# A change to a kernel

A Trainium2 kernel in raw Bass. Each change is traced through the code before it is run; then its result is given, and at the end why.

## The inputs

From the reference program:

~~~python
kernel_name = 'mk_decoder_preln_d1_seqx_r8_e352e4'
~~~

The reference program's inputs, by name, type and shape:

~~~text
x: float32 [64, 64, 128]
ctx_1024: float32 [64, 64, 128]
L0_attn_Wq: float32 [128, 128]
L0_attn_bq: float32 [128]
L0_attn_Wk: float32 [128, 128]
L0_attn_bk: float32 [128]
L0_attn_Wv: float32 [128, 128]
L0_attn_bv: float32 [128]
L0_attn_Wo: float32 [128, 128]
L0_attn_bo: float32 [128]
L0_attn_rel_key: float32 [256, 8]
L0_xattn_Wq: float32 [128, 128]
L0_xattn_bq: float32 [128]
L0_xattn_Wk: float32 [128, 128]
L0_xattn_bk: float32 [128]
L0_xattn_Wv: float32 [128, 128]
L0_xattn_bv: float32 [128]
L0_xattn_Wo: float32 [128, 128]
L0_xattn_bo: float32 [128]
L0_ffn_Wg: float32 [8, 128]
L0_ffn_bg: float32 [8]
L0_ffn_W1: float32 [8, 64, 128]
L0_ffn_W2: float32 [8, 128, 64]
~~~

## The kernel

This version passes the check below. Parts that the changes do not touch are left out, as marked.

~~~python
import concourse.bass as bass
import concourse.mybir as mybir
from concourse.alu_op_type import AluOpType as ALU
F32 = mybir.dt.float32
BF16 = mybir.dt.bfloat16
U32 = mybir.dt.uint32
ACT = mybir.ActivationFunctionType
AX = mybir.AxisListType
B, S, D = 64, 64, 128
H, HD = 16, 8
HP = H // 2
NPAIR = B // 2
CP = 4
NCH = NPAIR // CP
CT = CP * 128
HALF = CT // 2
SC = H * S
E, R = 8, 64
NC4 = E * R // 128
TOPK = 2
LORA = 2.0
EPS = 1e-5
NEG = -1.0e30
NSPLIT = 3
NPROD = 6
RUNS = ((0, 3, 0), (3, 2, 1), (5, 1, 2))
KROWS = 64 + NPROD * HD
VW = 18
def build(nc, x_in, ctx_in, w, out):
    from contextlib import ExitStack
    ctx = ExitStack()
    with ctx:
        def sb(name, shape, dt=F32):
            return ctx.enter_context(nc.sbuf_tensor(name, shape, dt))
        def sem(name):
            return ctx.enter_context(nc.semaphore(name))
        X = sb("X", [128, NPAIR, D])
# ... lines 38 to 60 left out
        V = sb("V", [128, NPAIR * 2, HP, VW])
# ... lines 62 to 67 left out
        qk = sb("qk", [128, 2, CT])
        qkr = sb("qkr", [128, 2, CT])
        parts = sb("parts", [128, 2, 2, NSPLIT, CT], BF16)
        relst = sb("relst", [128, 2, SC])
        relsh = sb("relsh", [128, 4, SC])
        cx = relst[:, 0, :].rearrange("p (s q d) -> p s q d", s=2, d=D)
        cxT = relst[:, 1, :].rearrange("p (s c) -> p s c", s=2)
        SS = sb("SS", [128, 2, H, S])
# ... lines 76 to 78 left out
        P = sb("P", [128, 2, SC])
        PT = sb("PT", [128, 2, SC])
# ... lines 81 to 99 left out
        partD = nc.dram_tensor("parts_scratch", [2, NCH, 2, NSPLIT, 2, HD, H, HALF], BF16, kind="Internal")
        PART = 2 * 128 * HALF
        relD = nc.dram_tensor("rel_scratch", [NPAIR, 128, SC], F32, kind="Internal")
        ps = ctx.enter_context(nc.psum_tensor("ps", [128, 8, 512], F32))
# ... lines 104 to 111 left out
        s_bo = sem("s_bo")
        s_xb = sem("s_xb")
        s_selb = sem("s_selb")
        s_ms = sem("s_ms")
# ... lines 116 to 120 left out
        s_rstd = sem("s_rstd")
        s_xn = sem("s_xn")
        s_xtp = sem("s_xtp")
        s_xnT = sem("s_xnT")
# ... lines 125 to 129 left out
        s_r = sem("s_r")
        s_p2 = sem("s_p2")
        s_q3 = sem("s_q3")
        s_k3 = sem("s_k3")
        s_pw = [sem(f"s_pw{h}") for h in range(2)]
# ... lines 135 to 172 left out
        def wait(eng, s, n):
            if isinstance(n, int) and n <= 0:
                return
            eng.wait_ge(s, n)
        def chunks(eng, body):
            for h in range(2):
                body(h, h, 0)
            with eng.Fori(1, NCH // 2) as i:
                for h in range(2):
                    body(i * 2 + h, h, i)
        def pipe(eng, body):
            body((0, 0, 0), None)
            body((1, 1, 0), (0, 0, 0))
            with eng.Fori(1, NCH // 2) as i:
                body((i * 2, 0, i), (i * 2 - 1, 1, i - 1))
                body((i * 2 + 1, 1, i), (i * 2, 0, i))
            body(None, (NCH - 1, 1, NCH // 2 - 1))
        def steps(eng, body, last):
            for u in range(8):
                body(u, u, 0)
            with eng.Fori(1, NPAIR // 8) as i:
                for u in range(8):
                    body(i * 8 + u, u, i)
            for u in range(last):
                body(NPAIR + u, u, None)
        def live(t, u, i, lag):
            if i is None:
                return u - lag < 0
            return not isinstance(t, int) or t >= lag
        def slot2(u):
            return u % 2
        RELBANK = ((6, 7), (1, 5))
        block = ctx.enter_context(nc.Block())
        @block.sync
        def _(sp):
# ... lines 208 to 211 left out
            sp.dma_start(brow[:, :, :], w["brow"]).then_inc(s_w1, 16)
            sp.dma_start(relrep[:, :], bass.AP(w["rel"].tensor, 0, [[S, HD], [0, H], [1, S]])).then_inc(s_rel, 16)
            sp.dma_start(X[:, CP:NPAIR, :], xv[:, CP:NPAIR, :]).then_inc(s_xr, 16)
            sp.dma_start(wall[:, 1, :, :], w["W"][1]).then_inc(s_w2, 16)
# ... lines 216 to 221 left out
            for a in (1, 2):
                n0 = (a - 1) * NCH
                def load_stack(c, h):
                    wait(sp, s_qk, (c - 1) * CP + (a - 1) * NPAIR)
                    base = ((a - 1) * NCH + c) * 2 * NSPLIT * PART
                    for par in range(2):
                        for m0, nm, part in RUNS:
                            rows = slice(64 * par + m0 * HD, 64 * par + (m0 + nm) * HD)
                            first = base + part * PART + par * PART // 2
                            sp.dma_start(Qst[rows, h, :, par, :],
                                         bass.AP(partD, first, [[0, nm], [H * HALF, HD], [1, H * HALF]])
                                         ).then_inc(s_st[h], 16)
                            first = base + NSPLIT * PART + par * PART // 2
                            sp.dma_start(Kst[rows, h, :, :],
                                         bass.AP(partD, first, [[PART, nm], [H * HALF, HD], [1, H * HALF]])
                                         ).then_inc(s_st[h], 16)
                def load_rel(t, k):
                    wait(sp, s_add, t - 3)
                    src = bass.AP(relD, t * 128 * SC + (S - 1), [[64 * SC, 2], [SC - 1, 64], [1, SC]])
                    sp.dma_start(relsh[:, k, :], src).then_inc(s_rl[k], 16)
                def project(lead, follow):
                    if lead and a == 2:
                        c, h, k = lead
                        wait(sp, s_ctp, c - 1)
                        sp.dma_start(cx[:, h, :, :], ctxv[:, bass.ds(c * CP, CP), :]).then_inc(s_ctx[h], 16)
                    if not follow:
                        return
                    c, h, k = follow
                    wait(sp, s_q3, c + 1 + n0)
                    wait(sp, s_k3, c + 1 + n0)
                    for z in range(2):
                        sp.dma_start(
                            bass.AP(partD, (((a - 1) * NCH + c) * 2 + z) * NSPLIT * PART,
                                    [[HALF, 128], [128 * HALF, NSPLIT * 2], [1, HALF]]),
                            parts[:, h, z, :, :].rearrange("p s (b c) -> p (s b) c", b=2)).then_inc(s_pw[h], 16)
                    if a == 1:
                        for r in range(CP):
                            t = c * CP + r
                            wait(sp, s_re0, t + 1)
                            wait(sp, s_re1, t + 1)
                            sp.dma_start(bass.AP(relD, t * 128 * SC, [[SC, 128], [1, SC]]),
                                         relst[:, r % 2, :]).then_inc(s_rw[r % 2], 16)
                    if isinstance(c, int) and c == 0:
                        if a == 1:
                            sp.wait_ge(s_sz, 2)
                        sp.wait_ge(s_pw[h], 32 * (n0 // 2 + 1))
                        load_stack(c, h)
                        if a == 1:
                            for q in range(2):
                                sp.wait_ge(s_rw[q], 32)
                            for r in range(CP):
                                load_rel(r, r)
                pipe(sp, project)
                for h in range(2):
                    sp.wait_ge(s_pw[h], 32 * (NCH // 2) * a)
                load_stack(1, 1)
                if a == 1:
                    for h in range(2):
                        sp.wait_ge(s_rw[h], 16 * (NPAIR // 2))
                def attend(c, h):
                    if a == 1:
                        for r in range(CP):
                            load_rel((c + 1) * CP + r, r)
                    load_stack(c + 2, h)
                with sp.Fori(0, NCH // 2 - 1) as i:
                    for h in range(2):
                        attend(i * 2 + h, h)
                if a == 1:
                    for r in range(CP):
                        load_rel((NCH - 1) * CP + r, r)
            def store(c, h, i):
                wait(sp, s_y, c + 1)
                outv = out.rearrange("(q b) s d -> (b s) q d", b=2)
                sp.dma_start(outv[:, bass.ds(c * CP, CP), :], yst[:, h, :, :]).then_inc(s_out[h], 16)
            chunks(sp, store)
            for h in range(2):
                sp.wait_ge(s_out[h], 16 * (NCH // 2))
        @block.gpsimd
        def _(pool):
            g = nc.gpsimd
            g.memset(ident[:, :], 0.0).then_inc(s_ms, 1)
            g.memset(maskneg[:, :], 0.0).then_inc(s_ms, 1)
            g.memset(ones[:, :], 1.0).then_inc(s_ms, 1)
            g.memset(nhalf[:, :], -0.5).then_inc(s_ms, 1)
            g.memset(ecst[:, :], 2.718281828459045).then_inc(s_ms, 1)
            g.iota(iota8[:, :], pattern=[[1, E]], base=0, channel_multiplier=0,
                   allow_small_or_imprecise_dtypes=True).then_inc(s_ms, 1)
            pool.wait_ge(s_ms, 6)
            g.affine_select(out=ident[:, :], in_=ident[:, :], compare_op=ALU.not_equal, fill=1.0,
                            base=0, pattern=[[-1, 128]], channel_multiplier=1).then_inc(s_cst, 1)
            for par in range(2):
                pool.wait_ge(s_cst, 1 + par)
                v = maskneg[par * 64:par * 64 + 64, :]
                g.affine_select(out=v, in_=v, compare_op=ALU.is_ge, fill=NEG, base=0,
                                pattern=[[-1, S]], channel_multiplier=1).then_inc(s_cst, 1)
            pool.wait_ge(s_cst, 3)
            g.tensor_copy(identb[:, :], ident[:, :]).then_inc(s_cst, 1)
            def power(n):
                wait(pool, s_stat, n + 1)
                g.tensor_tensor(rstd[:, :], veps[:, :], nhalf[:, :], ALU.pow).then_inc(s_rstd, 1)
            for a in (1, 2):
                n0 = (a - 1) * NCH
                def project(lead, follow):
                    if lead:
                        c, h, k = lead
                        power(c + n0)
                        if a == 1 and isinstance(c, int) and c == 0:
                            g.memset(Qst[:, :, :, :, :].rearrange("p a b c d -> p (a b c d)").bitcast(F32),
                                     0.0).then_inc(s_sz, 1)
                            g.memset(Kst[:, :, :, :].rearrange("p a b c -> p (a b c)").bitcast(F32),
                                     0.0).then_inc(s_sz, 1)
                    if follow:
                        c, h, k = follow
                        wait(pool, s_qf, 2 * (c + n0 + 1))
                        wait(pool, s_q3, c + n0)
                        g.tensor_tensor(qkr[:, 0, :], qk[:, 0, :], parts[:, h, 0, 0, :],
                                        ALU.subtract).then_inc(s_r, 1)
                        wait(pool, s_p2, c + n0 + 1)
                        g.tensor_tensor(parts[:, h, 0, 2, :], qkr[:, 0, :], parts[:, h, 0, 1, :],
                                        ALU.subtract).then_inc(s_q3, 1)
                    if lead:
                        c, h, k = lead
                        wait(pool, s_xn, c + n0 + 1)
                        if a == 1 and isinstance(c, int) and c == 0:
                            pool.wait_ge(s_bo, 1)
                        xs = X[:, bass.ds(c * CP, CP), :]
                        g.tensor_tensor(xs, xs, borep[:, a - 1:a, :].broadcast_to([128, CP, D]),
                                        ALU.add).then_inc(s_xb, 1)
                pipe(pool, project)
                if a == 1:
                    def attend(t, u, i):
                        wait(pool, s_mx, t + 1)
                        v = SS[:, slot2(u), :, :]
                        g.tensor_tensor(v, v, negm[:, slot2(u), :].unsqueeze(2).broadcast_to([128, H, S]),
                                        ALU.add).then_inc(s_sub, 1)
                    steps(pool, attend, 0)
            def ffn(c, h, i):
                power(c + 2 * NCH)
                wait(pool, s_dg, c + 1)
                g.tensor_tensor(egate[:, :], ecst[:, :], dgate[:, :], ALU.pow).then_inc(s_eg, 1)
            chunks(pool, ffn)
        @block.scalar
        def _(act):
            A = nc.scalar
            act.wait_ge(s_w1, NW1)
            for a in (1, 2):
                n0 = (a - 1) * NCH
                t0 = (a - 1) * NPAIR
                def project(lead, follow):
                    if follow:
                        c, h, k = follow
                        wait(act, s_qkp, c + n0 + 1)
                        qv = ps[:, 2, :].rearrange("p (q b i) -> p b i q", b=2, i=S)
                        wait(act, s_r, c + n0)
                        if a == 1:
                            wait(act, s_relp, c * CP)
                        A.activation(qk[:, 0, :].rearrange("p (b i q) -> p b i q", b=2, i=S), qv,
                                     ACT.Identity, bias=bcol[:, a - 1, 0:1]).then_inc(s_qf, 1)
                        wait(act, s_pw[h], 32 * (k + n0 // 2))
                        wait(act, s_qf, 2 * (c + n0) + 1)
                        A.copy(parts[:, h, 0, 0, :], qk[:, 0, :]).then_inc(s_qf, 1)
                        if a == 1 and isinstance(c, int) and c == 0:
                            act.wait_ge(s_vz, 3)
                        wait(act, s_vp, c + n0 + 1)
                        A.copy(V[0:64, bass.ds(c * 2 * CP, 2 * CP), :, 0:HD],
                               ps[0:64, 4, :].rearrange("p (b g d) -> p b g d", g=HP, d=HD)).then_inc(s_v0, 1)
                    def second_part(c, h):
                        wait(act, s_r, c + n0 + 1)
                        A.copy(parts[:, h, 0, 1, :], qkr[:, 0, :]).then_inc(s_p2, 1)
                    def copy_relative(c, rs):
                        for r in rs:
                            t = c * CP + r
                            wait(act, s_relp, t + 1)
                            wait(act, s_rw[r % 2], (c * 2 + r // 2) * 16)
                            A.copy(relst[:, r % 2, 0:512], ps[:, RELBANK[r % 2][0], :]).then_inc(s_re0, 1)
                    if follow and a == 1:
                        second_part(follow[0], follow[1])
                        copy_relative(follow[0], (0, 1))
                    if lead:
                        c, h, k = lead
                        wait(act, s_xtp, c + n0 + 1)
                        wait(act, s_vp, c + n0 - 1)
                        A.copy(xnT[:, h, :], ps[:, 0, :]).then_inc(s_xnT, 1)
                        if a == 2:
                            wait(act, s_ctp, c + 1)
                            A.copy(cxT[:, h, :], ps[:, 1, :]).then_inc(s_cxT, 1)
                    if follow and a == 1:
                        copy_relative(follow[0], (2, 3))
                    if follow and a == 2:
                        second_part(follow[0], follow[1])
                if a == 2:
                    act.wait_ge(s_pv, NPAIR)
                pipe(act, project)
                def attend(t, u, i):
                    if live(t, u, i, 1):
                        v = (u - 1) % 2
                        wait(act, s_t, 2 * (t + t0 - 2))
                        if a == 1:
                            wait(act, s_sub, t)
                            A.activation(P[:, v, :], SS[:, v, :, :].rearrange("p h j -> p (h j)"), ACT.Exp,
                                         scale=HD ** -0.5).then_inc(s_p, 1)
                        else:
                            wait(act, s_sub, t + t0)
                            A.activation(P[:, v, :], ps[:, 2 * v:2 * v + 2, :].rearrange("p k c -> p (k c)"),
                                         ACT.Exp).then_inc(s_p, 1)
                    if live(t, u, i, 2):
                        wait(act, s_t, 2 * (t + t0 - 2) + 1)
                        wait(act, s_pv, t + t0 - 3)
                        A.copy(PT[:, u % 2, 0:512], ps[:, 4, :]).then_inc(s_e0, 1)
                        wait(act, s_t, 2 * (t + t0 - 1))
                        A.copy(PT[:, u % 2, 512:1024], ps[:, 5, :]).then_inc(s_e1, 1)
                    if u % 4 == 3 and live(t, u, i, 4):
                        c = (t + t0 - 3)
                        if isinstance(t, int):
                            cn = (t + t0 - 3) // 4
                        else:
                            cn = i * 2 + (u - 3) // 4 + (a - 1) * NCH
                        wait(act, s_ot, cn)
                        A.copy(onT[:, :], ps[:, 7, :]).then_inc(s_onT, 1)
                steps(act, attend, 4)
            act.wait_ge(s_w2, NW2)
            A.copy(selb[:, :], selw[:, :]).then_inc(s_selb, 1)
            def ffn(lead, follow):
                def ranks(c, r):
                    wait(act, s_h, 4 * c + r + 1)
                    wait(act, s_hw, 4 * c + r - 1)
                    A.activation(hg[:, r % 2, :], ps[:, 4 + r % 2, :], ACT.Gelu).then_inc(s_g, 1)
                if follow:
                    c = follow[0]
                    wait(act, s_cfp, c + 1)
                    wait(act, s_hb, 4 * c)
                    A.copy(coefT[:, :], ps[0:NSPLIT * E, 2, 0:CT // 2].bitcast(BF16)).then_inc(s_cfT, 1)
                    ranks(c, 0)
                    ranks(c, 1)
                if lead:
                    c, h, k = lead
                    wait(act, s_xtp, c + 2 * NCH + 1)
                    wait(act, s_h, 4 * (c - 1))
                    A.copy(xnT[:, h, :], ps[:, 0, :]).then_inc(s_xnT, 1)
                if follow:
                    ranks(follow[0], 2)
                    ranks(follow[0], 3)
            pipe(act, ffn)
        @block.vector
        def _(dve):
            v = nc.vector
            def clear_v():
                v.memset(V[:, :, :, :], 0.0).then_inc(s_vz, 1)
                dve.wait_ge(s_vz, 1)
                v.memset(V[0:64, :, :, 2 * HD:2 * HD + 1], 1.0).then_inc(s_vz, 1)
                v.memset(V[64:128, :, :, 2 * HD + 1:VW], 1.0).then_inc(s_vz, 1)
            class Chain:
                def __init__(self, s, per):
                    self.s, self.per, self.n, self.base = s, per, 0, 0
                def at(self, i):
                    self.base, self.n = (i * self.per if i is not None else self.base), 0 if i is not None else self.n
                def link(self, ins):
                    ins.then_inc(self.s, 1)
                    self.n += 1
                    dve.wait_ge(self.s, self.base + self.n)
            def stats(n, c, ch):
                if isinstance(n, int) and n <= 1:
                    dve.wait_ge((s_x0, s_xr)[n], 16)
                wait(dve, s_rstd, n)
                for k in range(CP):
                    last = v.bn_stats(st6[:, k, :], X[:, c * CP + k, :])
                ch.link(last)
                v.memset(idle[:, :], 0.0)
                for k in range(CP):
                    last = v.bn_aggr(mv[:, k, :], st6[:, k, :])
                ch.link(last)
                v.tensor_scalar(veps[:, :], mv[:, :, 1], EPS, None, ALU.add).then_inc(s_stat, 1)
            def norm(n, c):
                wait(dve, s_rstd, n + 1)
                wait(dve, s_xtp, n)
                for k in range(CP):
                    last = v.tensor_scalar(xn[:, k, :], X[:, c * CP + k, :], mv[:, k, 0:1], rstd[:, k:k + 1],
                                           ALU.subtract, ALU.mult)
                last.then_inc(s_xn, 1)
            for a in (1, 2):
                n0 = (a - 1) * NCH
                t0 = (a - 1) * NPAIR
                chp = Chain(c_dve[a - 1], 2 * 2)
                def project(lead, follow):
                    if lead:
                        c, h, k = lead
                        if h == 0:
                            chp.at(k)
                        if a == 2:
                            dve.wait_ge(s_x, c + 1)
                        stats(c + n0, c, chp)
                        if a == 2 or not follow:
                            norm(c + n0, c)
                    if follow:
                        c, h, k = follow
                        wait(dve, s_qkp, c + n0 + 1)
                        kv = ps[:, 3, :].rearrange("p (q b i) -> p b q i", b=2, i=S)
                        v.tensor_scalar(qk[:, 1, :].rearrange("p (b q i) -> p b q i", b=2, i=S), kv,
                                        bcol[:, a - 1, 1:2], None, ALU.add).then_inc(s_kf, 1)
                        wait(dve, s_pw[h], 32 * (k + n0 // 2))
                        dve.wait_ge(s_kf, 4 * (c + n0) + 1)
                        v.tensor_copy(parts[:, h, 1, 0, :], qk[:, 1, :]).then_inc(s_kf, 1)
                        dve.wait_ge(s_kf, 4 * (c + n0) + 2)
                        v.tensor_tensor(qkr[:, 1, :], qk[:, 1, :], parts[:, h, 1, 0, :],
                                        ALU.subtract).then_inc(s_kf, 1)
                        dve.wait_ge(s_kf, 4 * (c + n0) + 3)
                        v.tensor_copy(parts[:, h, 1, 1, :], qkr[:, 1, :]).then_inc(s_kf, 1)
                        dve.wait_ge(s_kf, 4 * (c + n0) + 4)
                        v.tensor_tensor(parts[:, h, 1, 2, :], qkr[:, 1, :], parts[:, h, 1, 1, :],
                                        ALU.subtract).then_inc(s_k3, 1)
                    if lead:
                        c, h, k = lead
                        if a == 1 and isinstance(c, int) and c == 0:
                            clear_v()
                            dve.wait_ge(s_cst, 4)
                            v.tensor_reduce(headrow[:, :], ident[:, :].rearrange("p (d h) -> p h d", h=H), AX.X,
                                            ALU.add).then_inc(s_head, 1)
                            dve.wait_ge(s_head, 1)
                            dve.wait_ge(s_rel, 16)
                            v.tensor_tensor(relw[:, :, :], relrep[:, :].unsqueeze(1).broadcast_to([128, H, S]),
                                            headrow[:, :].unsqueeze(2).broadcast_to([128, H, S]),
                                            ALU.mult).then_inc(s_relw, 1)
                            dve.wait_ge(s_bop, 1)
                            v.tensor_copy(borep[:, :, :].rearrange("p a d -> p (a d)"),
                                          ps[:, 7, 0:2 * D]).then_inc(s_bo, 1)
                            dve.wait_ge(s_w1, NW1)
                    if follow:
                        c, h, k = follow
                        if lead and a == 1:
                            norm(lead[0], lead[0])
                        wait(dve, s_vp, c + n0 + 1)
                        v.tensor_copy(V[64:128, bass.ds(c * 2 * CP, 2 * CP), :, HD:2 * HD],
                                      ps[64:128, 4, :].rearrange("p (b g d) -> p b g d", g=HP, d=HD)).then_inc(s_v1, 1)
                        if a == 1:
                            for r in range(CP):
                                t = c * CP + r
                                wait(dve, s_relp, t + 1)
                                wait(dve, s_rw[r % 2], (c * 2 + r // 2) * 16)
                                v.tensor_copy(relst[:, r % 2, 512:1024], ps[:, RELBANK[r % 2][1], :]).then_inc(s_re1, 1)
                if a == 2:
                    dve.wait_ge(s_pv, NPAIR)
                pipe(dve, project)
                dve.wait_ge(s_xb, n0 + NCH)
                def attend(t, u, i):
                    if live(t, u, i, 0):
                        z = u % 2
                        wait(dve, s_qk, t + t0 + 1)
                        if a == 1:
                            wait(dve, s_p, t - 1)
                            dve.wait_ge(s_rl[u % 4], 16 * (i * 2 + u // 4 + 1))
                            v.tensor_tensor(SS[:, z, :, :].rearrange("p h j -> p (h j)"),
                                            ps[:, 2 * z:2 * z + 2, :].rearrange("p k c -> p (k c)"),
                                            relsh[:, u % 4, :], ALU.add).then_inc(s_add, 1)
                            wait(dve, s_add, t + 1)
                            wait(dve, s_sub, t - 1)
                            v.tensor_reduce(negm[:, z, :], SS[:, z, :, :], AX.X, ALU.max, negate=True).then_inc(s_mx, 1)
                        else:
                            wait(dve, s_sub, t + t0 - 1)
                            v.tensor_reduce(negm[:, z, :],
                                            ps[:, 2 * z:2 * z + 2, :].rearrange("p k (h j) -> p (k h) j", j=S),
                                            AX.X, ALU.max, negate=True).then_inc(c_dve[2], 1)
                            wait(dve, c_dve[2], 2 * t + 1)
                            v.tensor_copy(nhi[:, z, :], negm[:, z, :]).then_inc(c_dve[2], 1)
                            wait(dve, c_dve[2], 2 * t + 2)
                            v.tensor_tensor(nlo[:, z, :], negm[:, z, :], nhi[:, z, :], ALU.subtract).then_inc(s_mx, 1)
                    if live(t, u, i, 3):
                        wait(dve, s_pv, t + t0 - 2)
                        O = ps[:, 6, 0:HP * 2 * VW].rearrange("p (g b w) -> p g b w", b=2, w=VW)
                        v.reciprocal(rden[:, :].rearrange("p (g h) -> p g h", h=2),
                                     O[:, :, 0, 2 * HD:VW]).then_inc(c_dve[3], 1)
                        dve.wait_ge(c_dve[3], t + t0 - 2)
                        k = (u - 3) % 4
                        cs = ((u - 3) % 8) // 4
                        if k == 0 and (a == 2 or not isinstance(t, int) or t >= 11):
                            if isinstance(t, int):
                                cn = (t + t0 - 3) // 4
                            else:
                                cn = i * 2 + (u - 3) // 4 + (a - 1) * NCH
                            wait(dve, s_ot, cn - 1)
                        for par in range(2):
                            q = slice(par * 64, par * 64 + 64)
                            v.tensor_tensor(on[q, cs, k, :].rearrange("p (g h d) -> p g h d", h=2, d=HD),
                                            O[q, :, par, 0:2 * HD].rearrange("p g (h d) -> p g h d", d=HD),
                                            rden[q, :].rearrange("p (g h) -> p g h", h=2).unsqueeze(3)
                                            .broadcast_to([64, HP, 2, HD]), ALU.mult).then_inc(s_on, 1)
                    if u % 4 == 0 and live(t, u, i, 5):
                        if isinstance(t, int):
                            cl = (t - 8) // 4 if t >= 8 else t // 4 - 2
                            cl = t // 4 - 2
                        else:
                            cl = i * 2 + u // 4 - 2
                        if isinstance(cl, int) and cl < 0:
                            return
                        wait(dve, s_wo, cl + n0 + 1)
                        xs = X[:, bass.ds(cl * CP, CP), :].rearrange("p q d -> p (q d)")
                        v.tensor_tensor(xs, xs, ps[:, 7, :], ALU.add).then_inc(s_x, 1)
                steps(dve, attend, 5)
            chf = Chain(c_dve[4], 2 * 15)
            def gates(c):
                wait(dve, s_lgp, c + 1)
                chf.link(v.tensor_copy(lg[:, :, :].rearrange("p q e -> p (q e)"), ps[:, 1, 0:CP * E]))
                v.memset(idle[:, :], 0.0)
                for k in range(CP):
                    last = v.max(mx[:, k, :], lg[:, k, :])
                chf.link(last)
                wait(dve, s_eg, c)
                v.tensor_tensor(dgate[:, :], mx[:, :, 1], mx[:, :, 0], ALU.subtract).then_inc(s_dg, 1)
                for k in range(CP):
                    last = v.max_index(ix[:, k, :], mx[:, k, :], lg[:, k, :])
                chf.link(last)
                chf.link(v.tensor_copy(ixf[:, :, :], ix[:, :, 0:TOPK]))
                io = iota8[:, :].unsqueeze(1).broadcast_to([128, CP, E])
                for r in range(TOPK):
                    last = v.tensor_tensor(eq[:, r, :, :], io, ixf[:, :, r:r + 1].broadcast_to([128, CP, E]),
                                           ALU.is_equal)
                chf.link(last)
                wait(dve, s_eg, c + 1)
                chf.link(v.tensor_scalar(gate[:, 1, :], egate[:, :], 1.0, None, ALU.add))
                chf.link(v.reciprocal(gate[:, 0, :], gate[:, 1, :]))
                chf.link(v.tensor_tensor(gate[:, 1, :], gate[:, 0, :], egate[:, :], ALU.mult))
                for r in range(TOPK):
                    last = v.tensor_tensor(eq[:, r, :, :], eq[:, r, :, :],
                                           gate[:, r, :].unsqueeze(2).broadcast_to([128, CP, E]), ALU.mult)
                chf.link(last)
                wait(dve, s_cfp, c)
                chf.link(v.tensor_tensor(coef[:, :, :], eq[:, 0, :, :], eq[:, 1, :, :], ALU.add))
                chf.link(v.tensor_copy(coefp[:, :, 0, :], coef[:, :, :]))
                chf.link(v.tensor_tensor(coefr[:, :, :], coef[:, :, :], coefp[:, :, 0, :], ALU.subtract))
                chf.link(v.tensor_copy(coefp[:, :, 1, :], coefr[:, :, :]))
                v.tensor_tensor(coefp[:, :, 2, :], coefr[:, :, :], coefp[:, :, 1, :], ALU.subtract).then_inc(s_cf, 1)
            def weight(c, k):
                wait(dve, s_g, 4 * c + k + 1)
                wait(dve, s_hb, 4 * c + k + 1)
                wait(dve, s_yo, 4 * c + k - 1)
                v.tensor_tensor(hw[:, k % 2, :], ps[:, 3 if k % 2 else 6, :], hg[:, k % 2, :],
                                ALU.mult).then_inc(s_hw, 1)
            def residual(c, h, k):
                wait(dve, s_yo, 4 * c + 4)
                wait(dve, s_out[h], 16 * k)
                v.scalar_tensor_tensor(yst[:, h, :, :].rearrange("p q d -> p (q d)"), ps[:, 7, :], LORA,
                                       X[:, bass.ds(c * CP, CP), :].rearrange("p q d -> p (q d)"),
                                       ALU.mult, ALU.add).then_inc(s_y, 1)
            def ffn(lead, follow):
                if lead:
                    c, h, k = lead
                    if h == 0:
                        chf.at(k)
                    dve.wait_ge(s_x, c + NCH + 1)
                    stats(c + 2 * NCH, c, chf)
                    norm(c + 2 * NCH, c)
                if follow:
                    c, h, k = follow
                    if not (isinstance(c, int) and c == 0):
                        residual(c - 1, 1 - h, k - (1 - h))
                    weight(c, 0)
                    weight(c, 1)
                if lead:
                    gates(lead[0])
                if follow:
                    weight(c, 2)
                    weight(c, 3)
            pipe(dve, ffn)
            residual(NCH - 1, 1, NCH // 2 - 1)
        @block.tensor
        def _(pe):
            m = nc.tensor
            pe.wait_ge(s_cst, 4)
            def output_biases():
                pe.wait_ge(s_w1, NW1)
                pe.wait_ge(s_w2, NW2)
                for a in (1, 2):
                    o = ps[:, 7, (a - 1) * D:a * D]
                    m.matmul(o, bcol[:, a - 1, 2:3].broadcast_to([128, 128]), wt["o", a], start=True, stop=False)
                    last = m.matmul(o, ones[0:1, :], brow[0:1, a - 1, :], start=False, stop=True)
                last.then_inc(s_bop, 1)
            def transpose_chunk(bank, src, s_ready):
                for k in range(CP):
                    last = m.transpose(ps[:, bank, k * 128:(k + 1) * 128], src[:, k, :], ident[:, :])
                last.then_inc(s_ready, 1)
            for a in (1, 2):
                n0 = (a - 1) * NCH
                t0 = (a - 1) * NPAIR
                if a == 2:
                    pe.wait_ge(s_add, NPAIR)
                    pe.wait_ge(s_e0, NPAIR)
                src = xnT if a == 1 else cxT
                def transposes(c, h, k):
                    n = c + n0
                    wait(pe, s_xn, n + 1)
                    wait(pe, s_xnT, n)
                    transpose_chunk(0, xn, s_xtp)
                    if a == 2:
                        pe.wait_ge(s_ctx[h], 16 * (k + 1))
                        wait(pe, s_cxT, c)
                        transpose_chunk(1, cx[:, h, :, :], s_ctp)
                def queries_keys_values(c, h):
                    n = c + n0
                    wait(pe, s_xnT, n + 1)
                    wait(pe, s_qf, 2 * n)
                    wait(pe, s_kf, 4 * n - 2)
                    m.matmul(ps[:, 2, :], wt["q", a], xnT[:, h, :], start=True, stop=True)
                    if a == 2:
                        wait(pe, s_cxT, c + 1)
                    m.matmul(ps[:, 3, :], wt["k", a], src[:, h, :], start=True, stop=True).then_inc(s_qkp, 1)
                    wait(pe, s_v0, n)
                    wait(pe, s_v1, n)
                    for z in range(2):
                        o = ps[64 * z:64 * z + 64, 4, :]
                        wv = wt["v", a].rearrange("p (g h d) -> p g h d", h=2, d=HD)[:, :, z, :]
                        for k in range(2 * CP):
                            last = m.matmul(o[:, k * 64:(k + 1) * 64], src[:, h, k * S:(k + 1) * S], wv,
                                            start=True, stop=True)
                    last.then_inc(s_vp, 1)
                def relative(c, ks):
                    if isinstance(c, int) and c == 0 and ks[0] == 0:
                        pe.wait_ge(s_relw, 1)
                        pe.wait_ge(s_bo, 1)
                    wait(pe, s_qf, 2 * c + 1)
                    for k in ks:
                        t = c * CP + k
                        wait(pe, s_re0, t - 1)
                        wait(pe, s_re1, t - 1)
                        lhs = qk[:, 0, :].rearrange("p (c q) -> p q c", q=CP)[:, k, :]
                        for z in range(2):
                            last = m.matmul(ps[:, RELBANK[k % 2][z], :], lhs, relw[:, z * HP:(z + 1) * HP, :],
                                            start=True, stop=True)
                        last.then_inc(s_relp, 1)
                def project(lead, follow):
                    if follow:
                        queries_keys_values(*follow[:2])
                    if follow and a == 1:
                        relative(follow[0], (0, 1))
                    if lead:
                        transposes(*lead)
                        if a == 1 and isinstance(lead[0], int) and lead[0] == 0:
                            output_biases()
                    if follow and a == 1:
                        relative(follow[0], (2, 3))
                pipe(pe, project)
                pe.wait_ge(s_v0, n0 + NCH)
                pe.wait_ge(s_v1, n0 + NCH)
                pe.wait_ge(s_qf, 2 * (n0 + NCH))
                pe.wait_ge(s_kf, 4 * (n0 + NCH))
                if a == 1:
                    pe.wait_ge(s_re0, NPAIR)
                    pe.wait_ge(s_re1, NPAIR)
                def attend(t, u, i):
                    if live(t, u, i, 0):
                        z = u % 2
# ... lines 771 to 773 left out
                        for b in range(2):
# ... lines 775 to 778 left out
                            for h in range(HP):
                                k = (u % 4) * S
                                last = m.matmul(ps[:, 2 * z + b, h * S:(h + 1) * S],
                                                Qst[0:KROWS, u // 4, b * HP + h, :, :]
                                                .rearrange("p b (i q) -> p q (b i)", q=CP)[:, u % 4, :],
                                                Kst[0:KROWS, u // 4, b * HP + h, k:k + S],
                                                start=(a == 2 and h == 0), stop=(a == 1 and h == HP - 1),
                                                skip_group_check=True)
                        last.then_inc(s_qk, 1)
                    if a == 2 and live(t, u, i, 1):
                        z = (u - 1) % 2
                        wait(pe, s_mx, t + t0)
# ... lines 791 to 805 left out
                    if live(t, u, i, 3):
# ... lines 807 to 810 left out
                        for g in range(HP):
                            last = m.matmul(ps[:, 6, g * 2 * VW:(g + 1) * 2 * VW], PT[:, z, g * 128:(g + 1) * 128],
                                            V[:, bass.ds((t - 3) * 2, 2), g, :], start=True, stop=True)
                        last.then_inc(s_pv, 1)
                    if u % 4 == 3 and live(t, u, i, 7):
                        cs = ((u - 7) % 8) // 4
                        if isinstance(t, int):
                            cn = (t + t0 - 3) // 4
                        else:
# ... lines 820 to 822 left out
                        transpose_chunk(7, on[:, cs, :, :], s_ot)
                    if u % 4 == 0 and live(t, u, i, 5):
                        if isinstance(t, int):
                            cn = t // 4 - 1 + n0
                            if t < 8:
# ... lines 828 to 834 left out
                        last.then_inc(s_wo, 1)
                steps(pe, attend, 5)
            pe.wait_ge(s_p, 2 * NPAIR)
            pe.wait_ge(s_e1, 2 * NPAIR)
            pe.wait_ge(s_on, 4 * NPAIR)
            pe.wait_ge(s_selb, 1)
            def up(c, h, k):
                wait(pe, s_g, 4 * c + k - 1)
                m.matmul(ps[:, 4 + k % 2, :], w1[:, k * 128:(k + 1) * 128], xnT[:, h, :],
                         start=True, stop=True).then_inc(s_h, 1)
            def transposes(c, h):
                n = c + 2 * NCH
                wait(pe, s_xn, n + 1)
                wait(pe, s_xnT, n)
                transpose_chunk(0, xn, s_xtp)
            def logits(c, h):
                wait(pe, s_xnT, c + 2 * NCH + 1)
                wait(pe, s_dg, c)
                m.matmul(ps[:, 1, 0:CP * E], ones[0:1, :], bg[0:1, :].unsqueeze(1).broadcast_to([1, CP, E]),
                         start=True, stop=False, skip_group_check=True)
                for k in range(CP):
                    last = m.matmul(ps[:, 1, k * E:(k + 1) * E], xnT[:, h, k * 128:(k + 1) * 128], wg[:, :],
                                    start=False, stop=(k == CP - 1), skip_group_check=True)
                last.then_inc(s_lgp, 1)
            def spread(c):
                wait(pe, s_cf, c + 1)
                wait(pe, s_cfT, c)
                for k in range(CP):
                    last = m.transpose(ps[0:NSPLIT * E, 2, k * 64:(k + 1) * 64].bitcast(BF16),
                                       coefp[:, k, :, :].rearrange("p s e -> p (s e)"), identb[:, :])
                last.then_inc(s_cfp, 1)
                wait(pe, s_cfT, c + 1)
            def gate_rows(c, k):
                wait(pe, s_hw, 4 * c + k - 1)
                m.matmul(ps[:, 3 if k % 2 else 6, :], selb[:, k * 128:(k + 1) * 128], coefT[:, :],
                         start=True, stop=True).then_inc(s_hb, 1)
            def down(c, k):
                wait(pe, s_hw, 4 * c + k + 1)
                if k == 0:
                    if isinstance(c, int) and c == 0:
                        pe.wait_ge(s_x, 2 * NCH)
                    wait(pe, s_y, c)
                for q in range(CP):
                    last = m.matmul(ps[:, 7, q * 128:(q + 1) * 128], hw[:, k % 2, q * 128:(q + 1) * 128],
                                    w2[:, k, :], start=(k == 0 and q == 0), stop=(k == NC4 - 1),
                                    skip_group_check=True)
                last.then_inc(s_yo, 1)
            def ffn(lead, follow):
                if follow:
                    c, h = follow[:2]
                    up(c, h, 0)
                    spread(c)
                    gate_rows(c, 0)
                    up(c, h, 1)
                if lead:
                    transposes(*lead[:2])
                if follow:
                    gate_rows(c, 1)
                    up(c, h, 2)
                if lead:
                    logits(*lead[:2])
                if follow:
                    down(c, 0)
                    gate_rows(c, 2)
                    up(c, h, 3)
                    down(c, 1)
                    gate_rows(c, 3)
                    down(c, 2)
                    down(c, 3)
            pipe(pe, ffn)
def kernel(**inputs):
    import numpy as np
# ... lines 907 to 910 left out
    def put(name, a):
        a = np.ascontiguousarray(a)
        arrays["in_" + name] = a
        return nc.dram_tensor("in_" + name, a.shape, mybir.dt.from_np(a.dtype), kind="ExternalInput").ap()
# ... lines 915 to 918 left out
    def dh(m):
        return m.reshape(*m.shape[:-1], H, HD).swapaxes(-1, -2).reshape(m.shape)
    order = {"q": dh, "k": dh, "v": lambda m: m, "o": lambda m: m}
    W = np.stack([np.stack([order[n](g[f"L0_attn_W{n}"]) for n in "qkvo"], 1),
# ... lines 923 to 927 left out
    w["sel"] = put("sel", np.tile(np.repeat(np.eye(E, dtype=np.float32), R, axis=1), (NSPLIT, 1)))
# ... lines 929 to 933 left out
    out = nc.dram_tensor("out", (B, S, D), F32, kind="ExternalOutput").ap()
# ... lines 935 to 938 left out
~~~

## The check

Each version is built for the chip and then run in the instruction-level simulator with its race detector on. The run must end, and the outputs must be finite and agree with the reference within bounds. A version can fail by a data race, a semaphore race, a deadlock, NaN or inf, wrong values, a read of memory that it has not written, or a refusal by the build. The simulator fills memory that was never written with NaN and refuses most reads of bytes that still belong to an earlier tile. The race detector takes semaphore waits and drains, with what follows from them, as order. Queue order serves between TensorE's matmuls and transposes, except in the row-tile case below; on another engine it does not order a compute instruction's write after an earlier compute instruction's read, whatever the distance. It also counts as data races, when nothing orders them, two engines on one PSUM bank and 32-partition quadrant, reads included; two matmuls from different row tiles of one tiling mode into one bank and quadrant; and two Pool instructions in which different Q7 cores both read or both write the same 16 partitions, the cores being counted from each operand's start partition. A wait on an engine's compute instruction covers its earlier compute instructions. Most reads of SBUF or PSUM bytes last written under another tensor's name are refused, padding included.

## Change 1, to the kernel above

~~~diff
--- before.py
+++ after.py
@@ -332,29 +332,32 @@
                                      0.0).then_inc(s_sz, 1)
                     if follow:
                         c, h, k = follow
+                        if not (isinstance(c, int) and c == 0):
+                            third_part(c - 1, 1 - h)
                         wait(pool, s_qf, 2 * (c + n0 + 1))
                         wait(pool, s_q3, c + n0)
                         g.tensor_tensor(qkr[:, 0, :], qk[:, 0, :], parts[:, h, 0, 0, :],
                                         ALU.subtract).then_inc(s_r, 1)
-                        wait(pool, s_p2, c + n0 + 1)
-                        g.tensor_tensor(parts[:, h, 0, 2, :], qkr[:, 0, :], parts[:, h, 0, 1, :],
-                                        ALU.subtract).then_inc(s_q3, 1)
-                    if lead:
-                        c, h, k = lead
-                        wait(pool, s_xn, c + n0 + 1)
-                        if a == 1 and isinstance(c, int) and c == 0:
+                def third_part(c, h):
+                    wait(pool, s_p2, c + n0 + 1)
+                    g.tensor_tensor(parts[:, h, 0, 2, :], qkr[:, 0, :], parts[:, h, 0, 1, :],
+                                    ALU.subtract).then_inc(s_q3, 1)
+                pipe(pool, project)
+                third_part(NCH - 1, 1)
+                def attend(t, u, i):
+                    if u % 4 == 1:
+                        wait(pool, s_xn, n0 + NCH)
+                        if a == 1 and isinstance(t, int):
                             pool.wait_ge(s_bo, 1)
-                        xs = X[:, bass.ds(c * CP, CP), :]
+                        xs = X[:, bass.ds(t - 1, CP), :]
                         g.tensor_tensor(xs, xs, borep[:, a - 1:a, :].broadcast_to([128, CP, D]),
                                         ALU.add).then_inc(s_xb, 1)
-                pipe(pool, project)
-                if a == 1:
-                    def attend(t, u, i):
+                    if a == 1:
                         wait(pool, s_mx, t + 1)
                         v = SS[:, slot2(u), :, :]
                         g.tensor_tensor(v, v, negm[:, slot2(u), :].unsqueeze(2).broadcast_to([128, H, S]),
                                         ALU.add).then_inc(s_sub, 1)
-                    steps(pool, attend, 0)
+                steps(pool, attend, 0)
             def ffn(c, h, i):
                 power(c + 2 * NCH)
                 wait(pool, s_dg, c + 1)
@@ -561,7 +564,6 @@
                 if a == 2:
                     dve.wait_ge(s_pv, NPAIR)
                 pipe(dve, project)
-                dve.wait_ge(s_xb, n0 + NCH)
                 def attend(t, u, i):
                     if live(t, u, i, 0):
                         z = u % 2
@@ -612,12 +614,13 @@
                             cl = i * 2 + u // 4 - 2
                         if isinstance(cl, int) and cl < 0:
                             return
+                        wait(dve, s_xb, cl + n0 + 1)
                         wait(dve, s_wo, cl + n0 + 1)
                         xs = X[:, bass.ds(cl * CP, CP), :].rearrange("p q d -> p (q d)")
                         v.tensor_tensor(xs, xs, ps[:, 7, :], ALU.add).then_inc(s_x, 1)
                 steps(dve, attend, 5)
             chf = Chain(c_dve[4], 2 * 15)
-            def gates(c):
+            def experts(c):
                 wait(dve, s_lgp, c + 1)
                 chf.link(v.tensor_copy(lg[:, :, :].rearrange("p q e -> p (q e)"), ps[:, 1, 0:CP * E]))
                 v.memset(idle[:, :], 0.0)
@@ -629,6 +632,7 @@
                 for k in range(CP):
                     last = v.max_index(ix[:, k, :], mx[:, k, :], lg[:, k, :])
                 chf.link(last)
+            def gates(c):
                 chf.link(v.tensor_copy(ixf[:, :, :], ix[:, :, 0:TOPK]))
                 io = iota8[:, :].unsqueeze(1).broadcast_to([128, CP, E])
                 for r in range(TOPK):
@@ -668,17 +672,22 @@
                         chf.at(k)
                     dve.wait_ge(s_x, c + NCH + 1)
                     stats(c + 2 * NCH, c, chf)
-                    norm(c + 2 * NCH, c)
                 if follow:
                     c, h, k = follow
                     if not (isinstance(c, int) and c == 0):
                         residual(c - 1, 1 - h, k - (1 - h))
+                if lead:
+                    norm(lead[0] + 2 * NCH, lead[0])
+                if follow:
                     weight(c, 0)
                     weight(c, 1)
                 if lead:
+                    experts(lead[0])
+                if follow:
+                    weight(c, 2)
+                if lead:
                     gates(lead[0])
                 if follow:
-                    weight(c, 2)
                     weight(c, 3)
             pipe(dve, ffn)
             residual(NCH - 1, 1, NCH // 2 - 1)
~~~

### Trace

**1. The hunks, in order.**
- Pool `project`: the subtraction that fills `parts[:, h, 0, 2, :]` and raises `s_q3` moves into `third_part`. It is called for chunk c-1 at the next follow, and once after the pipe for chunk 7.
- Pool `project` loses the bias addition into X, with its `s_xn` and `s_bo` waits and its `s_xb` increment. The addition goes into Pool `attend`, at u%4==1, on `X[:, bass.ds(t - 1, CP), :]`. `steps(pool, attend, 0)` now runs for both values of a.
- DVE loses `dve.wait_ge(s_xb, n0 + NCH)` and gains `wait(dve, s_xb, cl + n0 + 1)` before its residual addition.
- DVE `gates` is split into `experts` and `gates`.
- DVE `ffn`: `norm` moves after `residual`, and `weight(c, 2)` moves between the two gate halves.

**2. Operands and names of `third_part`.** It is defined after `project` but before `pipe(pool, project)` runs, so the name exists when called. Its operands are the same SBUF tensors as before. For follow c it is called with slot 1-h, which is the slot of chunk c-1. Legal.

**3. Does the next subtract overwrite `qkr[:, 0, :]` too early?** The next write of `qkr[:, 0, :]` is Pool's own subtract for chunk c, after `wait(pool, s_q3, c + n0)`. That count includes `third_part(c-1)`, which itself waited for `s_p2` at c + n0, so ACT's `second_part` read is finished as well. At a == 2, c = 0 the wait is for 8, which the call after the pipe supplies. Ordered.

**4. Who now depends on the later `s_q3`?** SP, in follow c, issues `wait(sp, s_q3, c + 1 + n0)` before the two stores of parts. In a == 1 the four relative stores come after that same wait:
`sp.dma_start(bass.AP(relD, ...), relst[:, r % 2, :]).then_inc(s_rw[r % 2], 16)`.
So `s_rw` depends on `s_q3` of the same chunk. Its consumers are the copies into `relst` on ACT and DVE, each with `wait(..., s_rw[r % 2], (c * 2 + r // 2) * 16)`.

**5. First trips by hand, a = 1.** NCH = 32/4 = 8.

Pool:
- body(0, None): `power(0)` waits for s_stat ≥ 1; then the memsets.
- body(1, 0): `power(1)` waits for s_stat ≥ 2. Follow 0 has integer c equal to 0, so there is no `third_part`. The subtract raises s_r to 1. The body ends with s_q3 = 0.
- body(2, 1), the first trip of the Fori: `power(2)` comes first and waits for s_stat ≥ 3. Only after it does `third_part(0)` run and raise s_q3 to 1.

DVE:
- body(0, None): stats(0) gives s_stat = 1, then norm(0), the V clear, headrow, relw and borep.
- body(1, 0): stats(1) gives s_stat = 2. The key parts follow (s_k3 = 1), then norm(1), then the V copy. The relative loop with c = 0 is next:
  - r = 0: `s_rw[0]` ≥ 0, no wait.
  - r = 1: `s_rw[1]` ≥ 0, no wait.
  - r = 2: `s_rw[0]` ≥ (0 + 1)·16 = 16.
- body(2, 1): stats(2) would give s_stat = 3.

SP:
- body(1, 0), follow 0: `wait(sp, s_q3, 1)`, then s_k3 ≥ 1, then the parts stores, then the relative store of t = 0, which raises s_rw[0] to 16.

**6. Do these waits close a cycle?**
- DVE at r = 2 of chunk 0 needs s_rw[0] ≥ 16, which only SP's store of t = 0 provides.
- SP is held at s_q3 ≥ 1.
- s_q3 reaches 1 only from `third_part(0)`, which stands behind `power(2)` in Pool's stream.
- `power(2)` needs s_stat ≥ 3, which only DVE's stats(2) provides.
- stats(2) stands after the r = 2 wait in DVE's stream.

Each engine issues its own stream in order, so none can skip its wait. The cycle is DVE, SP, Pool, DVE.

**7. Could another source break it?** The only printed increment of `s_stat` is the last line of `stats`, called once per lead, so after body(1, 0) the value is 2. `s_q3` is raised in `third_part` only, and `s_rw` by SP's relative stores only. The left-out parts of the Pool, DVE and SP streams (initial loads, helpers, `kernel`) contain none of these project bodies. In the earlier code the third part sat in body(1, 0) itself, before any wait for stats(2), so SP could go on while DVE waited at r = 2. ACT is held as well: `copy_relative(0, (2, 3))` waits for s_rw[0] ≥ 16. The timing of loads does not matter, since the cycle rests on counts alone.

**8. Does anything fail before this point?** Until the stall Pool has done two powers, the memsets and one subtract. The subtract waited for s_qf ≥ 2, so both `qk` and `parts[:, 0, 0, 0, :]` are written. ACT's `second_part(0)` runs behind s_r ≥ 1. PE's banks 6, 7, 1 and 5 are guarded by waits the diff does not touch. No earlier race or unwritten read appears.

**9. The moved bias addition.** At u = 1 and 5, t-1 is 0 and 4, then i·8 and i·8+4, so all eight chunks are covered with eight increments per a. The wait `s_xn` ≥ n0 + 8 covers every norm and stats read of X. DVE's addition for chunk cl waits for s_xb ≥ cl + n0 + 1. At the last cl = 7, a = 2, that is 16, the number supplied. The order holds, though it is reached only after the stall.

**10. The removed block wait on `s_xb`.** For a == 2, reuse of `negm` is still held by `s_sub` ≥ t + 31, and DVE has waited for s_pv ≥ 32, which follows all of Pool's attend work in a = 1. Nothing is lost there.

**11. The ffn split.** `experts` keeps three links and `gates` the remaining ten; with the two of `stats` that makes 15 per lead, as `2 * 15` requires. `norm` still precedes PE's transposes through s_xn, and `residual(c-1)` needs only `down(c-1, 3)`, from the previous PE body. `weight(c, 2)` before `gates` needs s_hb 4c + 3, which PE issues after the logits; those need only xnT and s_dg of earlier chunks. No new cycle shows.

**12. Weighing.** Step 6 gives a stall that is certain on every schedule, in the first chunk of the first attention layer, before any of the other moved work runs. The kernel should be expected to stop with DVE, SP, Pool and ACT waiting: a deadlock.

Verdict before the run: it deadlocks (chance of passing: 3 in 100).

### Result

The version deadlocked.

~~~text
DeadlockException: Deadlock detected!
simulate(): machine quiescent with 8 timeline(s) still parked — deadlock:
  Core 0: SP waits for PL, PL waits for DVE, DVE waits for SP.
  The program has branches, so an instruction said to be still to come may never run.
  Core 0: SP is stuck at I-65 (EventSemaphore, just before kernel.py:253): s_q3 (Sem129) is 0 and must be >= 1. PL I-822 (TensorTensor, kernel.py:343) would add 1, but comes 2 instructions after I-818, where PL is stuck; 7 more instructions would add to it.
  Core 0: PL is stuck at I-818 (TensorTensor, kernel.py:321): s_stat (Sem117) is 2 and must be >= 3. DVE I-1981 (TensorScalarPtr, kernel.py:496) would add 1, but comes 21 instructions after I-1920, where DVE is stuck; 9 more instructions would add to it.
  Core 0: DVE is stuck at I-1920 (TensorCopy, kernel.py:563): s_rw0 (Sem139) is 0 and must be >= 16. SP I-70 (DMACopy, kernel.py:262) would add 16, but comes 4 instructions after I-65, where SP is stuck; 7 more instructions would add to it.
  Core 0: PE is stuck at I-3652 (RegisterAlu, just before kernel.py:755): s_qf (Sem125) is 2 and must be >= 3. ACT I-1080 (Activation, kernel.py:381) would add 1, but comes 8 instructions after I-1062, where ACT is stuck; 13 more instructions would add to it.
  Core 0: ACT is stuck at I-1062 (TensorCopy, kernel.py:399): s_rw0 (Sem139) is 0 and must be >= 16. SP I-70 (DMACopy, kernel.py:262) would add 16, but comes 4 instructions after I-65, where SP is stuck; 7 more instructions would add to 
~~~

## Trying a fix

Step 6 found it: SP's `s_q3` is 0 for 1, PL's `s_stat` 2 for 3, DVE's `s_rw0` 0 for 16. PE and ACT only follow; ACT's line is cut. `third_part(c - 1, 1 - h)` must precede `power(c + n0)`, since the third power needs DVE past chunk 0.

~~~diff
--- before.py
+++ after.py
@@ -323,4 +323,6 @@
                 n0 = (a - 1) * NCH
                 def project(lead, follow):
+                    if follow and not (isinstance(follow[0], int) and follow[0] == 0):
+                        third_part(follow[0] - 1, 1 - follow[1])
                     if lead:
                         c, h, k = lead
@@ -333,6 +335,4 @@
                     if follow:
                         c, h, k = follow
-                        if not (isinstance(c, int) and c == 0):
-                            third_part(c - 1, 1 - h)
                         wait(pool, s_qf, 2 * (c + n0 + 1))
                         wait(pool, s_q3, c + n0)
~~~

`third_part(0)` now waits only for `s_p2`, which ACT raises before its relative copies, so SP can store and DVE can reach the next `stats`. In the second layer, `second_part` needs only the previous body's power. Each layer still makes eight `s_q3` increments. The remaining risk is the moved bias addition, whose second-layer increments run without waits between them, and the expert split; both were hidden by the stall, but their counts agree. Chance of passing: 87 in 100.

The patched version passed the check.

The run confirms that the moved call ends the stall and that the bias addition and expert split now pass; it was not run on a chip. The patch cures the fault but gives up `power` ahead of `third_part`, also at a == 2, where no relative store runs. The forecast errs on "without waits": each addition follows `wait(pool, s_xn, n0 + NCH)`, which is already met after the first. `second_part` also waits for `s_r`.

## Why change 1 failed

An engine that issues in order must not place an increment behind a wait that depends on that increment, directly or through other engines; this follows from the code. Before the change the third part ran in the same body as its subtract, ahead of the next `power`. The cycle rests on counts that hold on every schedule, so a chip would hang as well (not run).

The trace in hindsight. Step 6 decided it: the run reported the three-engine cycle that it traced.

Step 11 is wrong at one point: "`residual(c-1)` needs only `down(c-1, 3)`". It also has `wait(dve, s_out[h], 16 * k)`, so it depends on SP's output stores too. This did not bear on the result. Step 4's list of the consumers of `s_rw` is incomplete: SP itself also waits on it, with `sp.wait_ge(s_rw[q], 32)` and `sp.wait_ge(s_rw[h], 16 * (NPAIR // 2))`; both stand after the stall, so this changes nothing either.

Step 7 rested in part on left-out lines when it said what they contain; the message's list of remaining increments agrees with it. It also speaks of left-out parts of the Pool and DVE streams, but of these three streams only SP's has lines marked as left out. Steps 9 to 11 found no fault in the moved bias addition and the ffn split; the patched version leaves both as they were and passes, which agrees in the simulator.

To carry over. When an operation that raises a semaphore is deferred to the next trip of a software pipeline, list the waits it now stands behind on its own queue, and follow each back to see whether it depends on that increment, directly or through other engines, as here over SP's store.
